# Three-layer feature-interaction network with a three-layer dense head

A Trainium2 kernel in raw Bass, and a series of changes to it. Each change is traced through the code, then its result is given.

The kernel gathers 40 embeddings of 16 values for 512 rows in four tiles of 128 rows, splits them into three bf16 parts and turns them into `x0s`. Each tile runs 160 slots: in each slot the tensor engine computes one four-field block of layer 2 into a rotating PSUM bank, and the vector engine ("Y") or the scalar and pool engines ("Z") scale it by `x0t` and accumulate it. Between blocks the tensor engine prepares layer 1 of the next chunk with `rotated` and `layer1`, and uses bank `MISC` for one small job after another, each numbered by `s_misc` and released by `s_took`. Layer 3 works on the contracted sums in `gsb`, and a dense head follows after the last tile. The pool, scalar, vector and tensor engines walk the same slot numbering, and counting semaphores, most of them started at `BASE` = 64 or one below, order the hand-overs of the tile loop.

## The inputs

The reference program's inputs, by name, type and shape:

~~~text
dense_ctx: float32 [512, 16]
ids: int32 [512, 40]
tbl_0: float32 [125000, 16]
tbl_1: float32 [1250, 16]
tbl_2: float32 [125000, 16]
tbl_3: float32 [1250, 16]
tbl_4: float32 [125000, 16]
tbl_5: float32 [1250, 16]
tbl_6: float32 [1000, 16]
tbl_7: float32 [125000, 16]
tbl_8: float32 [1250, 16]
tbl_9: float32 [1000, 16]
tbl_10: float32 [1000, 16]
tbl_11: float32 [1000, 16]
tbl_12: float32 [12500, 16]
tbl_13: float32 [1250, 16]
tbl_14: float32 [1000, 16]
tbl_15: float32 [1000, 16]
tbl_16: float32 [1250, 16]
tbl_17: float32 [1000, 16]
tbl_18: float32 [125000, 16]
tbl_19: float32 [1250, 16]
tbl_20: float32 [1250, 16]
tbl_21: float32 [125000, 16]
tbl_22: float32 [125000, 16]
tbl_23: float32 [125000, 16]
tbl_24: float32 [1000, 16]
tbl_25: float32 [1250, 16]
tbl_26: float32 [12500, 16]
tbl_27: float32 [125000, 16]
tbl_28: float32 [1250, 16]
tbl_29: float32 [1250, 16]
tbl_30: float32 [12500, 16]
tbl_31: float32 [125000, 16]
tbl_32: float32 [1000, 16]
tbl_33: float32 [1250, 16]
tbl_34: float32 [1000, 16]
tbl_35: float32 [1000, 16]
tbl_36: float32 [125000, 16]
tbl_37: float32 [125000, 16]
tbl_38: float32 [1250, 16]
tbl_39: float32 [125000, 16]
W_top1: float32 [400, 512]
b_top1: float32 [512]
W_top2: float32 [512, 256]
b_top2: float32 [256]
W_top3: float32 [256, 1]
L0_rec_k0: float32 [128, 40, 40]
L0_rec_k1: float32 [128, 128, 40]
L0_rec_k2: float32 [128, 128, 40]
~~~

## The kernel

This version passes the check below.

~~~python
from contextlib import ExitStack
import concourse.bass as bass
from concourse import mybir
F32 = mybir.dt.float32
F32R = mybir.dt.float32r
BF16 = mybir.dt.bfloat16
I32 = mybir.dt.int32
ALU = mybir.AluOpType
ACT = mybir.ActivationFunctionType
AX = mybir.AxisListType
B = 512
M = 40
D = 16
H = 128
DENSE = 16
N1, N2 = 512, 256
P = 128
TILES = B // P
CH = 512
CHUNKS = D * P // CH
GB = P // D
NG = CH // P
TG = NG * CHUNKS
DT = 8
PARTS = 3
XK = PARTS * M
SHIFTS = M // 2 + 1
S_IN = P // M
KP = S_IN * M
K1B = SHIFTS // S_IN
P1_RING = 4
R = 4
BLOCKS = M // R
SLOTS = NG * BLOCKS
TSLOTS = CHUNKS * SLOTS
SHARE_GATHERING, SHARE_REST = "YZYZYZYZYZ", "ZYZYZZYZYZ"
GATHERING = 8
GATHER_AT = [m * 5 // 2 for m in range(M)]
BLK_BANKS = 4
TMP_RING = 4
ACC = 2
AT_U1, AT_PICK = 1, 8
AT_V = [3 + 4 * i for i in range(K1B)]
MM_LAG = 4
AT_X1 = 36
AT_G = 5
AT_FINAL = 3
AT_TURN = (36, 39)
AT_SPLIT = 26
AT_L3 = 26
L3_STEP = 5
AT_L3_END = AT_L3 + M // L3_STEP
FIRST = 32
WARM = 30
LAG = 2 * GB
BASE = 64
def share(k):
    return (SHARE_GATHERING if k % TSLOTS < GATHERING * BLOCKS else SHARE_REST)[k % BLOCKS]
def count(kind, k):
    if k < 0:
        return count(kind, k + TSLOTS) - count(kind, TSLOTS - 1)
    return sum(share(x) == kind for x in range(k + 1))
def adds(k):
    if k < 0:
        return adds(k + TSLOTS) - adds(TSLOTS - 1)
    return sum(share(x) == "Z" and not first_of(x) for x in range(k + 1))
def first_of(k):
    return share(k) not in [share(x) for x in range(k // BLOCKS * BLOCKS, k)]
NY, NZ, NADD = count("Y", TSLOTS - 1), count("Z", TSLOTS - 1), adds(TSLOTS - 1)
def misc_items(q, last):
    items = [(AT_G + BLOCKS * n, "G", n) for n in range(NG)]
    if not (last and q == CHUNKS - 1):
        items += [(AT_U1, "U1", 0), (AT_PICK, "PICK", 0)]
    if q == CHUNKS - 2 and not last:
        items += [(at, "T", i) for i, at in enumerate(AT_TURN)]
    return sorted(items)
MISC0 = 2
NMISC = sum(len(misc_items(q, False)) for q in range(CHUNKS))
assert NADD % TMP_RING == 0 and TSLOTS % BLK_BANKS == 0 and CHUNKS * K1B % P1_RING == 0
def misc_of(q, what, i, last):
    before = sum(len(misc_items(x, last)) for x in range(q))
    return before + [x[1:] for x in misc_items(q, last)].index((what, i))
def build(nc, t_):
    ctx = ExitStack()
    with ctx:
        def sb(name, shape, dt=F32):
            return ctx.enter_context(nc.sbuf_tensor(name, shape, dt))
        ids_now = sb("ids_now", [P, M], I32)
        emb = sb("emb", [P, M * D])
        rest = sb("rest", [P, D, M])
        parts = sb("parts", [P, D, XK], BF16)
        x0s = sb("x0s", [XK, CHUNKS * CH], BF16)
        x0t = sb("x0t", [P, 2, NG, M])
        u1 = sb("u1", [KP, CH])
        p1 = sb("p1", [KP, P1_RING, CH])
        x1h = sb("x1h", [H, 2, CH], F32R)
        x1l = sb("x1l", [H, 2, CH], F32R)
        acc = sb("acc", [P, 2, ACC + R, H])
        tmp_z = sb("tmp_z", [P, TMP_RING, R, H])
        x2t = sb("x2t", [P, 2, H])
        diag = sb("diag", [P, 2, GB, M + 1])
        mask = sb("mask", [P, GB])
        gsb = sb("gsb", [H, M + 1, P + LAG])
        k1h = sb("k1h", [H, M, H], F32R)
        k1l = sb("k1l", [H, M, H], F32R)
        k1raw = sb("k1raw", [H, M, H])
        k2w = sb("k2w", [H, M, H])
        k0w = sb("k0w", [KP, K1B, H])
        k0_turned = sb("k0_turned", [KP, K1B * H])
        rot = sb("rot", [XK, (K1B + 1) * KP], BF16)
        pick = sb("pick", [XK, M], BF16)
        ident_b = sb("ident_b", [P, P], BF16)
        ROT_N = (K1B + 1) * KP
        consts = sb("consts", [P, ROT_N + M + P])
        z1 = sb("z1", [P, B])
        z2 = sb("z2", [P, LAG + B])
        z3 = sb("z3", [P, LAG + B])
        dense = sb("dense", [DENSE, B])
        w1 = sb("w1", [P, 3, N1])
        w1d = sb("w1d", [DENSE, N1])
        w2 = sb("w2", [P, N1 // P, N2])
        w3 = sb("w3", [P, N2 // P])
        b1 = sb("b1", [P, N1 // P])
        b2 = sb("b2", [P, N2 // P])
        h1 = sb("h1", [P, N1 // P, B])
        h2 = sb("h2", [P, N2 // P, B])
        y = sb("y", [1, B])
        ps = ctx.enter_context(nc.psum_tensor("ps", [P, 8, CH], F32))
        ACC1, VB, MISC = 4, 5, 7
        L3_BANK = VB + 1
        H1_BANKS, H2_BANKS, Y_BANK = (ACC1, VB, VB + 1, 0), (1, 2), 3
        def sem(name):
            return ctx.enter_context(nc.semaphore(name))
        s_ids = sem("s_ids")
        s_const = sem("s_const")
        s_k0 = sem("s_k0")
        s_k1 = sem("s_k1")
        s_mask = sem("s_mask")
        s_tail = sem("s_tail")
        s_first = sem("s_first")
        s_gather = sem("s_gather")
        s_out = sem("s_out")
        s_sel = sem("s_sel")
        s_k1h = sem("s_k1h")
        s_k1l = sem("s_k1l")
        s_k0w = sem("s_k0w")
        s_zero = sem("s_zero")
        s_turned = sem("s_turned")
        s_x0s = sem("s_x0s")
        s_h1_ps, s_h1, s_h2_ps, s_h2, s_y_ps, s_y = (sem(x) for x in ("s_h1_ps", "s_h1", "s_h2_ps", "s_h2", "s_y_ps", "s_y"))
        s_part0 = sem("s_part0")
        s_rest = sem("s_rest")
        s_part1 = sem("s_part1")
        s_parts = sem("s_parts")
        s_misc = sem("s_misc")
        s_took = sem("s_took")
        s_v = sem("s_v")
        s_p1 = sem("s_p1")
        s_mm1 = sem("s_mm1")
        s_x1h = sem("s_x1h")
        s_x1l = sem("s_x1l")
        s_z1 = sem("s_z1")
        s_blk = sem("s_blk")
        s_y4 = sem("s_y4")
        s_z4 = sem("s_z4")
        s_add = sem("s_add")
        s_x2t = sem("s_x2t")
        s_diag = sem("s_diag")
        s_l3 = sem("s_l3")
        s_z3 = sem("s_z3")
        s_z2 = sem("s_z2")
        passed = sem("passed")
        def wait_alone(eng, s, value):
            eng.wait_ge(s, value)
            eng.sem_inc(passed, 1)
        def misc_count(t, q, what, i, last):
            return t * NMISC + (BASE + MISC0 + misc_of(q, what, i, last) + 1)
        def gathered(t):
            return t * (M * 16) + (M - FIRST) * 16
        def split_range(part):
            return (slice(0, FIRST), slice(FIRST, M), slice(0, M))[part]
        def tile_loop(eng, body):
            with eng.Fori(0, TILES - 1) as t:
                body(t, False)
            body(TILES - 1, True)
        block = ctx.enter_context(nc.Block())
        @block.sync
        def _(sp):
            def load(out, name, s):
                sp.dma_start(out, t_[name]).then_inc(s, 16)
            sp.dma_start(ids_now[:, :], t_["ids"][0:P, :]).then_inc(s_ids, 16)
            load(consts[:, :], "consts", s_const)
            load(k0w[:, :, :], "k0_straight", s_k0)
            load(k0_turned[:, :], "k0_turned", s_k0)
            load(mask[:, :], "mask", s_mask)
            load(k1raw[:, :, :], "k1", s_k1)
            load(k2w[:, :, :], "k2", s_tail)
            sp.dma_start(w1[:, :, :], t_["W_top1"][0:3 * P, :].rearrange("(k p) n -> p k n", p=P)
                         ).then_inc(s_tail, 16)
            sp.dma_start(w1d[:, :], t_["W_top1"][3 * P:3 * P + DENSE, :]).then_inc(s_tail, 16)
            sp.dma_start(w2[:, :, :], t_["W_top2"].rearrange("(k p) n -> p k n", p=P)).then_inc(s_tail, 16)
            load(w3[:, :], "w3", s_tail)
            load(b1[:, :], "b1", s_tail)
            load(b2[:, :], "b2", s_tail)
            load(dense[:, :], "dense", s_tail)
            sp.wait_ge(s_first, FIRST * 16)
            with sp.Fori(1, TILES) as t:
                sp.wait_ge(s_gather, t * (M * 16) - FIRST * 16)
                sp.dma_start(ids_now[:, :], t_["ids"][bass.ds(t * P, P), :]).then_inc(s_ids, 16)
            sp.wait_ge(s_y, 1)
            sp.dma_start(t_["out"], y[:, :]).then_inc(s_out, 16)
            sp.wait_ge(s_out, 16)
        @block.gpsimd
        def _(pool):
            pool.sem_inc(s_add, BASE)
            def gather(m, s):
                nc.gpsimd.indirect_dma_start(
                    emb[:, m * D:(m + 1) * D], None, t_[f"tbl_{m}"],
                    bass.IndirectOffsetOnAxis(ap=ids_now[:, m:m + 1], axis=0)).then_inc(s, 16)
            def tile(t, last):
                for k in range(TSLOTS):
                    if share(k) == "Z" and not first_of(k):
                        n = k // BLOCKS
                        wait_alone(pool, s_z4, t * NZ + (BASE + count("Z", k)))
                        wait_alone(pool, s_add, t * NADD + (BASE + adds(k) - 1))
                        nc.gpsimd.tensor_tensor(acc[:, n % 2, ACC:, :], acc[:, n % 2, ACC:, :],
                                                tmp_z[:, (adds(k) - 1) % TMP_RING, :, :],
                                                ALU.add).then_inc(s_add, 1)
                    if not last and k in GATHER_AT:
                        if k == 0:
                            wait_alone(pool, s_ids, (t + 2) * 16)
                            wait_alone(pool, s_rest, t + (BASE + 1))
                        gather(GATHER_AT.index(k), s_gather)
            pool.wait_ge(s_ids, 16)
            for m in range(M):
                gather(m, s_first if m < FIRST else s_gather)
            tile_loop(pool, tile)
        @block.scalar
        def _(act):
            for s in (s_took, s_x1h, s_z4, s_z2, s_z3):
                act.sem_inc(s, BASE)
            for s in (s_part0, s_part1):
                act.sem_inc(s, BASE - 1)
            act.wait_ge(s_const, 16)
            nc.scalar.copy(rot[:, :], consts[0:XK, 0:ROT_N])
            nc.scalar.copy(pick[:, :], consts[0:XK, ROT_N:ROT_N + M])
            nc.scalar.copy(ident_b[:, :], consts[:, ROT_N + M:ROT_N + M + P]).then_inc(s_sel, 1)
            act.wait_ge(s_k1, 16)
            for i in range(5):
                m = slice(i * M // 5, (i + 1) * M // 5)
                nc.scalar.copy(k1h[:, m, :], k1raw[:, m, :]).then_inc(s_k1h, 1)
            emb_dm = emb[:, :].rearrange("p (m d) -> p d m", m=M)
            x0_db = x0s[:, :].rearrange("p (b d) -> p d b", d=D)
            def split0(t, part=2):
                act.wait_ge(s_gather, gathered(t)) if part else act.wait_ge(s_first, FIRST * 16)
                m = split_range(part)
                nc.scalar.copy(parts[:, :, m], emb_dm[:, :, m]).then_inc(s_part0, 1)
            def split1(t, part=2):
                act.wait_ge(s_rest, t + (BASE + min(part, 1)))
                m = split_range(part)
                nc.scalar.copy(parts[:, :, M + m.start:M + m.stop], rest[:, :, m]).then_inc(s_part1, 1)
            def took_turned(i, bank, b, s):
                nc.scalar.copy(x0_db[:, i * DT:(i + 1) * DT, b],
                               ps[0:XK, bank, :].bitcast(BF16)[:, 0:DT * P].rearrange("p (d b) -> p d b", d=DT)[:, :, b]
                               ).then_inc(s, 1)
            def took_u1(c, value):
                wait_alone(act, s_p1, c * K1B + BASE)
                act.wait_ge(s_misc, value)
                nc.scalar.copy(u1[:, :], ps[0:KP, MISC, :]).then_inc(s_took, 1)
            def took_pick(slot, diag_value, value):
                wait_alone(act, s_diag, diag_value)
                act.wait_ge(s_misc, value)
                nc.scalar.copy(x0t[:, slot, :, :],
                               ps[:, MISC, 0:NG * M].rearrange("p (n m) -> p n m", m=M)).then_inc(s_took, 1)
            def contracted(place):
                nc.scalar.copy(gsb[:, :, place * GB:(place + 1) * GB].rearrange("p m b -> p b m"),
                               ps[:, MISC, 0:GB * (M + 1)].rearrange("p (b m) -> p b m", b=GB)).then_inc(s_took, 1)
            def lead_x1(c, slot):
                wait_alone(act, s_blk, (c - 1) * SLOTS + BASE)
                act.wait_ge(s_mm1, (c + 1) * K1B + BASE)
                nc.scalar.copy(x1h[:, slot, :], ps[:, ACC1, :]).then_inc(s_x1h, 1)
            def tile(t, last):
                for k in range(TSLOTS):
                    q, s = divmod(k, SLOTS)
                    c = t * CHUNKS + q
                    g, n, b = k // BLOCKS, s // BLOCKS, k % BLOCKS
                    if share(k) == "Z":
                        wait_alone(act, s_blk, t * TSLOTS + (BASE + k + 1))
                        if first_of(k):
                            wait_alone(act, s_x2t, t * TG + (BASE + g))
                            out = acc[:, g % 2, ACC:, :]
                        else:
                            wait_alone(act, s_add, t * NADD + (BASE + adds(k) - TMP_RING))
                            out = tmp_z[:, (adds(k) - 1) % TMP_RING, :, :]
                        for r in range(R):
                            m = R * b + r
                            last_ = nc.scalar.activation(out[:, r, :], ps[:, k % BLK_BANKS, r * H:(r + 1) * H],
                                                         ACT.Copy, scale=x0t[:, q % 2, n, m:m + 1])
                        last_.then_inc(s_z4, 1)
                    if q == CHUNKS - 2 and not last:
                        if s == AT_SPLIT:
                            split0(t + 1)
                        if s == AT_SPLIT + 4:
                            split1(t + 1)
                    if q == CHUNKS - 1 and s == AT_L3_END and not last:
                        act.wait_ge(s_l3, t + (BASE + 1))
                        nc.scalar.copy(z3[:, bass.ds(t * P, P)], ps[:, L3_BANK, 0:P]).then_inc(s_z3, 1)
                        nc.scalar.copy(z2[:, bass.ds(t * P, P)], gsb[:, M, 0:P]).then_inc(s_z2, 1)
                    if s == AT_X1 and not (last and q == CHUNKS - 1):
                        lead_x1(c + 1, (q + 1) % 2)
                    for at, what, i in misc_items(q, last):
                        if at != s:
                            continue
                        value = misc_count(t, q, what, i, last)
                        if what == "U1":
                            took_u1(c + 1, value)
                        if what == "PICK":
                            took_pick((q + 1) % 2, c * NG + BASE, value)
                        if what == "T":
                            act.wait_ge(s_misc, value)
                            took_turned(i, MISC, slice(0, P), s_took)
                        if what == "G":
                            wait_alone(act, s_z2, t + (BASE + (g == TG - 1 and not last)))
                            wait_alone(act, s_misc, value)
                            place = g + 1 if last else (g + 1) % TG
                            contracted(place)
            split0(0, 0)
            split1(0, 0)
            split0(0, 1)
            split1(0, 1)
            for i in range(D // DT):
                act.wait_ge(s_turned, i + 1)
                took_turned(i, i, slice(0, CH // D), s_x0s)
            took_u1(0, BASE + 1)
            took_pick(0, BASE, BASE + 2)
            for i in range(D // DT):
                took_turned(i, i, slice(CH // D, P), s_x0s)
            lead_x1(0, 0)
            tile_loop(act, tile)
            end = misc_count(TILES - 1, CHUNKS - 1, "G", NG - 1, True)
            act.wait_ge(s_misc, end + 1)
            contracted(TG + 1)
            act.wait_ge(s_took, end + 1)
            nc.scalar.copy(z2[:, (TILES - 1) * P:], gsb[:, M, :]).then_inc(s_z2, 1)
            act.wait_ge(s_misc, end + 2)
            nc.scalar.copy(z3[:, (TILES - 1) * P:], ps[:, MISC, 0:P + LAG]).then_inc(s_z3, 1)
            act.wait_ge(s_tail, 8 * 16)
            for i in range(N1 // P):
                act.wait_ge(s_h1_ps, i + 1)
                nc.scalar.activation(h1[:, i, :], ps[:, H1_BANKS[i], :], ACT.Relu, bias=b1[:, i:i + 1]).then_inc(s_h1, 1)
            for i in range(N2 // P):
                act.wait_ge(s_h2_ps, i + 1)
                nc.scalar.activation(h2[:, i, :], ps[:, H2_BANKS[i], :], ACT.Relu, bias=b2[:, i:i + 1]).then_inc(s_h2, 1)
            act.wait_ge(s_y_ps, 1)
            nc.scalar.copy(y[:, :], ps[0:1, Y_BANK, :]).then_inc(s_y, 1)
        @block.vector
        def _(dve):
            for s in (s_p1, s_x1l, s_z1, s_y4, s_x2t, s_diag):
                dve.sem_inc(s, BASE)
            for s in (s_rest, s_parts):
                dve.sem_inc(s, BASE - 1)
            for buf in (acc[:, 1, :, :], diag[:, 1, :, 0:M], gsb[:, :, 0:GB]):
                nc.vector.memset(buf, 0.0).then_inc(s_zero, 1)
            dve.wait_ge(s_mask, 16)
            for i in range(2):
                nc.vector.tensor_copy(diag[:, i, :, M], mask[:, :]).then_inc(s_zero, 1)
            dve.wait_ge(s_zero, 5)
            dve.wait_ge(s_k0, 32)
            k0_flat = k0w[:, :, :].rearrange("p k o -> p (k o)")
            nc.vector.tensor_tensor(k0_flat, k0_flat, k0_turned[:, :], ALU.add).then_inc(s_k0w, 1)
            for i in range(5):
                m = slice(i * M // 5, (i + 1) * M // 5)
                dve.wait_ge(s_k1h, i + 1)
                nc.vector.tensor_tensor(k1l[:, m, :], k1raw[:, m, :], k1h[:, m, :].bitcast(F32),
                                        ALU.subtract).then_inc(s_k1l, 1)
            emb_dm = emb[:, :].rearrange("p (m d) -> p d m", m=M)
            def split_rest(t, part=2):
                dve.wait_ge(s_part0, t + (BASE + min(part, 1)))
                m = split_range(part)
                nc.vector.tensor_tensor(rest[:, :, m], emb_dm[:, :, m], parts[:, :, m], ALU.subtract).then_inc(s_rest, 1)
            def split2(t, part=2):
                dve.wait_ge(s_part1, t + (BASE + min(part, 1)))
                m = split_range(part)
                nc.vector.tensor_tensor(parts[:, :, 2 * M + m.start:2 * M + m.stop], rest[:, :, m],
                                        parts[:, :, M + m.start:M + m.stop], ALU.subtract).then_inc(s_parts, 1)
            def pairs(c, q, i, u1_value):
                at = K1B * q + i
                wait_alone(dve, s_v, c * K1B + (BASE + i + 1))
                wait_alone(dve, s_mm1, c * K1B + (BASE + i + 1 - P1_RING))
                if i == 0:
                    wait_alone(dve, s_took, u1_value)
                nc.vector.tensor_tensor(p1[:, at % P1_RING, :], u1[:, :], ps[0:KP, VB + at % 2, :],
                                        ALU.mult).then_inc(s_p1, 1)
            def rest_x1(c, slot, cols):
                wait_alone(dve, s_x1h, c + (BASE + 1))
                nc.vector.tensor_tensor(x1l[:, slot, :], ps[:, ACC1, :], x1h[:, slot, :].bitcast(F32),
                                        ALU.subtract).then_inc(s_x1l, 1)
                nc.vector.tensor_reduce(z1[:, cols], ps[:, ACC1, :].rearrange("p (b d) -> p b d", d=D),
                                        AX.X, ALU.add).then_inc(s_z1, 1)
            def final(t, g, contracted):
                slot = (g - 1) % 2
                k = g * BLOCKS - 1
                wait_alone(dve, s_y4, t * (R * NY) + (BASE + R * count("Y", k)))
                wait_alone(dve, s_add, t * NADD + (BASE + adds(k)))
                wait_alone(dve, s_misc, contracted)
                nc.vector.tensor_reduce(x2t[:, slot, :], acc[:, slot, :, :].rearrange("p r h -> p h r"),
                                        AX.X, ALU.add).then_inc(s_x2t, 1)
            def tile(t, last):
                for k in range(TSLOTS):
                    q, s = divmod(k, SLOTS)
                    c = t * CHUNKS + q
                    g, n, b = k // BLOCKS, s // BLOCKS, k % BLOCKS
                    def contracted(x):
                        if x >= 0:
                            return misc_count(t, (x + 1) // NG, "G", (x + 1) % NG, last)
                        return misc_count(t - 1, (x + 1 + TG) // NG, "G", (x + 1 + TG) % NG, False)
                    if share(k) == "Y":
                        wait_alone(dve, s_blk, t * TSLOTS + (BASE + k + 1))
                        done = BASE + R * (count("Y", k) - 1)
                        if first_of(k):
                            wait_alone(dve, s_x2t, t * TG + (BASE + g))
                        for r in range(R):
                            m = R * b + r
                            out = acc[:, g % 2, r % ACC, :]
                            src = ps[:, k % BLK_BANKS, r * H:(r + 1) * H]
                            factor = x0t[:, q % 2, n, m:m + 1]
                            if first_of(k) and r < ACC:
                                nc.vector.tensor_scalar(out, src, factor, None, ALU.mult).then_inc(s_y4, 1)
                            else:
                                wait_alone(dve, s_y4, t * (R * NY) + (done + r - ACC + 1))
                                nc.vector.scalar_tensor_tensor(out=out, in0=src, scalar=factor, in1=out,
                                                               op0=ALU.mult, op1=ALU.add).then_inc(s_y4, 1)
                    if b == AT_FINAL:
                        final(t, g, contracted(g - 3))
                    if b == AT_G:
                        wait_alone(dve, s_misc, contracted(g - 2))
                        wait_alone(dve, s_blk, t * TSLOTS + (BASE + q * SLOTS + 1))
                        nc.vector.tensor_tensor(diag[:, g % 2, :, 0:M],
                                                x0t[:, q % 2, n, :].unsqueeze(1).to_broadcast([P, GB, M]),
                                                mask[:, :].unsqueeze(2).to_broadcast([P, GB, M]),
                                                ALU.mult).then_inc(s_diag, 1)
                    if not (last and q == CHUNKS - 1):
                        for i in range(K1B):
                            if s == AT_V[i] + 1:
                                pairs(c + 1, (q + 1) % CHUNKS, i, misc_count(t, q, "U1", 0, last))
                        if s == AT_X1 + 1:
                            rest_x1(c + 1, (q + 1) % 2, bass.ds((c + 1) * (CH // D), CH // D) if not last
                                    else slice((c + 1) * (CH // D), (c + 2) * (CH // D)))
                    if q == CHUNKS - 2 and not last:
                        if s == AT_SPLIT + 2:
                            split_rest(t + 1)
                        if s == AT_SPLIT + 6:
                            split2(t + 1)
            for part in range(2):
                split_rest(0, part)
                split2(0, part)
            for i in range(K1B):
                pairs(0, 0, i, BASE + 1)
            rest_x1(0, 0, slice(0, CH // D))
            tile_loop(dve, tile)
            final(TILES - 1, TG, misc_count(TILES - 1, (TG - 2) // NG, "G", (TG - 2) % NG, True))
        @block.tensor
        def _(pe):
            for s in (s_misc, s_v, s_mm1, s_blk, s_l3):
                pe.sem_inc(s, BASE)
            def bank_free(value):
                pe.wait_ge(s_took, value - 1)
            def turn(i, bank, s):
                out = ps[0:XK, bank, :].bitcast(BF16)
                for d in range(DT):
                    last = nc.tensor.transpose(out[:, d * P:(d + 1) * P], parts[:, i * DT + d, :], ident_b[:, :])
                last.then_inc(s, 1)
            def three_copies(q, value):
                bank_free(value)
                nc.tensor.matmul(ps[0:KP, MISC, :], rot[:, K1B * KP:(K1B + 1) * KP], x0s[:, q * CH:(q + 1) * CH],
                                 start=True, stop=True).then_inc(s_misc, 1)
            def turn_back(q, value):
                bank_free(value)
                for n in range(NG):
                    col = q * CH + n * P
                    last = nc.tensor.matmul(ps[:, MISC, n * M:(n + 1) * M], x0s[:, col:col + P], pick[:, :],
                                            start=True, stop=True)
                last.then_inc(s_misc, 1)
            def rotated(c, q, i):
                pe.wait_ge(s_p1, c * K1B + (BASE + i - 1))
                nc.tensor.matmul(ps[0:KP, VB + (K1B * q + i) % 2, :], rot[:, i * KP:(i + 1) * KP],
                                 x0s[:, q * CH:(q + 1) * CH], start=True, stop=True).then_inc(s_v, 1)
            def layer1(c, q, i):
                if i == 0:
                    pe.wait_ge(s_z1, c + BASE)
                pe.wait_ge(s_p1, c * K1B + (BASE + i + 1))
                nc.tensor.matmul(ps[:, ACC1, :], k0w[:, i, :], p1[:, (K1B * q + i) % P1_RING, :],
                                 start=(i == 0), stop=(i == K1B - 1)).then_inc(s_mm1, 1)
            def contract(g, x2t_value, diag_value, value):
                pe.wait_ge(s_x2t, x2t_value)
                pe.wait_ge(s_diag, diag_value)
                bank_free(value)
                nc.tensor.matmul(ps[:, MISC, 0:GB * (M + 1)], x2t[:, (g - 1) % 2, :],
                                 diag[:, (g - 1) % 2, :, :].rearrange("p b m -> p (b m)"),
                                 start=True, stop=True).then_inc(s_misc, 1)
            def layer3(bank, n, fields):
                for m in fields:
                    mm = nc.tensor.matmul(ps[:, bank, 0:n], k2w[:, m, :], gsb[:, m, 0:n],
                                          start=(m == 0), stop=(m == M - 1))
                return mm
            def tile(t, last):
                for k in range(TSLOTS):
                    q, s = divmod(k, SLOTS)
                    c = t * CHUNKS + q
                    g, n, b = k // BLOCKS, s // BLOCKS, k % BLOCKS
                    if s == 0:
                        pe.wait_ge(s_x1l, c + (BASE + 1))
                    old = k - BLK_BANKS
                    if share(old) == "Y":
                        pe.wait_ge(s_y4, t * (R * NY) + (BASE + R * count("Y", old)))
                    else:
                        pe.wait_ge(s_z4, t * NZ + (BASE + count("Z", old)))
                    cols = slice(n * P, (n + 1) * P)
                    for i, (x_, w_) in enumerate(((x1h, k1h), (x1h, k1l), (x1l, k1h))):
                        mm = nc.tensor.matmul(ps[:, k % BLK_BANKS, :], x_[:, q % 2, cols],
                                              w_[:, R * b:R * (b + 1), :].rearrange("p m o -> p (m o)"),
                                              start=(i == 0), stop=(i == 2))
                    mm.then_inc(s_blk, 1)
                    if not (last and q == CHUNKS - 1):
                        nq = (q + 1) % CHUNKS
                        for i in range(K1B):
                            if s == AT_V[i]:
                                if q == 0 and i == 0:
                                    pe.wait_ge(s_z3, t + BASE)
                                rotated(c + 1, nq, i)
                            if s == AT_V[i] + MM_LAG:
                                layer1(c + 1, nq, i)
                    if q == CHUNKS - 1 and AT_L3 <= s < AT_L3_END and not last:
                        if s == AT_L3:
                            pe.wait_ge(s_p1, (c + 1) * K1B + (BASE + K1B - 1))
                            pe.wait_ge(s_took, misc_count(t, q, "G", (AT_L3 - 1) // BLOCKS, last))
                        mm = layer3(L3_BANK, P, range((s - AT_L3) * L3_STEP, (s - AT_L3 + 1) * L3_STEP))
                        if s == AT_L3_END - 1:
                            mm.then_inc(s_l3, 1)
                    for at, what, i in misc_items(q, last):
                        if at != s:
                            continue
                        value = misc_count(t, q, what, i, last)
                        if what == "U1":
                            three_copies((q + 1) % CHUNKS, value)
                        if what == "PICK":
                            turn_back((q + 1) % CHUNKS, value)
                        if what == "T":
                            pe.wait_ge(s_parts, t + (BASE + 2))
                            bank_free(value)
                            turn(i, MISC, s_misc)
                        if what == "G":
                            contract(g, t * TG + (BASE + g + 1), t * TG + (BASE + g), value)
            pe.wait_ge(s_sel, 1)
            pe.wait_ge(s_part0, BASE)
            for i in range(WARM):
                nc.tensor.matmul(ps[0:KP, L3_BANK, :], rot[:, 0:KP], rot[:, 0:CH], start=True, stop=True)
            pe.wait_ge(s_parts, BASE + 1)
            for i in range(D // DT):
                turn(i, i, s_turned)
            pe.wait_ge(s_x0s, D // DT)
            three_copies(0, BASE + 1)
            rotated(0, 0, 0)
            turn_back(0, BASE + 2)
            rotated(0, 0, 1)
            pe.wait_ge(s_k0w, 1)
            for i in range(K1B):
                layer1(0, 0, i)
                if i + 2 < K1B:
                    rotated(0, 0, i + 2)
            pe.wait_ge(s_x0s, 2 * (D // DT))
            pe.wait_ge(s_k1l, 5)
            pe.wait_ge(s_zero, 5)
            pe.wait_ge(s_tail, 8 * 16)
            pe.wait_ge(s_took, BASE + MISC0)
            tile_loop(pe, tile)
            end = misc_count(TILES - 1, CHUNKS - 1, "G", NG - 1, True)
            pe.wait_ge(s_z1, BASE + TILES * CHUNKS)
            pe.wait_ge(s_z3, BASE + TILES - 1)
            def top1(i, k, start=False, stop=False):
                w, z = ((w1[:, 0, :], z1[:, :]), (w1[:, 1, :], z2[:, LAG:]), (w1[:, 2, :], z3[:, LAG:]),
                        (w1d[:, :], dense[:, :]))[k]
                return nc.tensor.matmul(ps[:, H1_BANKS[i], :], w[:, i * P:(i + 1) * P], z, start=start, stop=stop)
            for i in range(2):
                top1(i, 0, start=True)
                top1(i, 3)
            contract(TG, BASE + TILES * TG + 1, BASE + TILES * TG, end + 1)
            top1(2, 0, start=True)
            top1(2, 3)
            pe.wait_ge(s_took, end + 1)
            layer3(MISC, P + LAG, range(M)).then_inc(s_misc, 1)
            pe.wait_ge(s_y4, BASE + TILES * R * NY)
            pe.wait_ge(s_z4, BASE + TILES * NZ)
            top1(3, 0, start=True)
            top1(3, 3)
            pe.wait_ge(s_z2, BASE + TILES)
            for i in range(N1 // P):
                top1(i, 1)
            pe.wait_ge(s_z3, BASE + TILES)
            for i in range(N1 // P):
                top1(i, 2, stop=True).then_inc(s_h1_ps, 1)
            for i in range(N2 // P):
                for k in range(N1 // P):
                    pe.wait_ge(s_h1, k + 1)
                    mm = nc.tensor.matmul(ps[:, H2_BANKS[i], :], w2[:, k, i * P:(i + 1) * P], h1[:, k, :],
                                          start=(k == 0), stop=(k == N1 // P - 1))
                mm.then_inc(s_h2_ps, 1)
            for k in range(N2 // P):
                pe.wait_ge(s_h2, k + 1)
                mm = nc.tensor.matmul(ps[0:1, Y_BANK, :], w3[:, k:k + 1], h2[:, k, :],
                                      start=(k == 0), stop=(k == N2 // P - 1))
            mm.then_inc(s_y_ps, 1)
def lay_out(inputs):
    import numpy as np
    a = {f"tbl_{m}": inputs[f"tbl_{m}"] for m in range(M)}
    a["ids"] = inputs["ids"]
    a["dense"] = inputs["dense_ctx"].T
    k0 = inputs["L0_rec_k0"].transpose(1, 2, 0)
    straight = np.zeros((KP, K1B, H), k0.dtype)
    turned = np.zeros((KP, K1B, H), k0.dtype)
    fields = np.arange(M)
    for s in range(SHIFTS):
        k, i = divmod(s, S_IN)
        other = (fields + s) % M
        straight[i * M:(i + 1) * M, k] = k0[fields, other]
        if 0 < s < M // 2:
            turned[i * M:(i + 1) * M, k] = k0[other, fields]
    a["k0_straight"] = straight
    a["k0_turned"] = turned.reshape(KP, K1B * H)
    a["k1"] = inputs["L0_rec_k1"].transpose(1, 2, 0)
    a["k2"] = inputs["L0_rec_k2"].transpose(1, 2, 0)
    a["W_top1"] = inputs["W_top1"]
    a["W_top2"] = inputs["W_top2"]
    a["w3"] = inputs["W_top3"].reshape(N2 // P, P).T
    a["b1"] = inputs["b_top1"].reshape(N1 // P, P).T
    a["b2"] = inputs["b_top2"].reshape(N2 // P, P).T
    m_of = np.arange(XK) % M
    rows = np.arange(KP)
    shift = [(rows % M + k * S_IN + rows // M) % M for k in range(K1B)] + [rows % M]
    consts = np.zeros((P, (K1B + 1) * KP + M + P), np.float32)
    consts[0:XK, 0:(K1B + 1) * KP] = m_of[:, None] == np.concatenate(shift)[None, :]
    consts[0:XK, (K1B + 1) * KP:(K1B + 1) * KP + M] = m_of[:, None] == fields[None, :]
    consts[:, (K1B + 1) * KP + M:] = np.eye(P)
    a["consts"] = consts
    a["mask"] = (np.arange(P)[:, None] // D == np.arange(GB)[None, :]).astype(np.float32)
    return {k: np.ascontiguousarray(v) for k, v in a.items()}
def kernel(**inputs):
    import numpy as np
    import concourse.bacc as bacc
    from concourse.bass_utils import run_bass_kernel_spmd
    nc = bacc.Bacc("TRN2", target_bir_lowering=False, num_devices=1)
    laid = lay_out({k: np.asarray(v) for k, v in inputs.items()})
    tensors = {k: nc.dram_tensor(f"in_{k}", v.shape, mybir.dt.from_np(v.dtype), kind="ExternalInput").ap()
               for k, v in laid.items()}
    out = nc.dram_tensor("out_y", (B, 1), F32, kind="ExternalOutput").ap()
    tensors["out"] = out.rearrange("b o -> o b")
    build(nc, tensors)
    r = run_bass_kernel_spmd(nc, [{f"in_{k}": v for k, v in laid.items()}], core_ids=[0])
    return r.results[0]["out_y"]
~~~

## The check

Each version is built for the chip and then run in the instruction-level simulator with its race detector on. The run must end, and the outputs must be finite and agree with the reference within bounds. A version can fail by a data race (a PSUM bank conflict among them), a semaphore race, a deadlock, NaN or inf, wrong values, a read of memory that it has not written, or a refusal by the build. The simulator fills memory that was never written with NaN and refuses most reads of bytes that still belong to an earlier tile.

## Change 1, to the kernel above

~~~diff
--- before.py
+++ after.py
@@ -122,8 +122,9 @@
         w3 = sb("w3", [P, N2 // P])
         b1 = sb("b1", [P, N1 // P])
         b2 = sb("b2", [P, N2 // P])
-        h1 = sb("h1", [P, N1 // P, B])
-        h2 = sb("h2", [P, N2 // P, B])
+        top = k1raw[:, :, :].rearrange("p m o -> p (m o)")
+        h1 = top[:, 0:N1 // P * B].rearrange("p (i b) -> p i b", b=B)
+        h2 = top[:, N1 // P * B:(N1 + N2) // P * B].rearrange("p (i b) -> p i b", b=B)
         y = sb("y", [1, B])
         ps = ctx.enter_context(nc.psum_tensor("ps", [P, 8, CH], F32))
         ACC1, VB, MISC = 4, 5, 7
@@ -144,6 +145,8 @@
         s_k1h = sem("s_k1h")
         s_k1l = sem("s_k1l")
         s_k0w = sem("s_k0w")
+        s_k0h = sem("s_k0h")
+        s_k0l = sem("s_k0l")
         s_zero = sem("s_zero")
         s_turned = sem("s_turned")
         s_x0s = sem("s_x0s")
@@ -156,6 +159,8 @@
         s_took = sem("s_took")
         s_v = sem("s_v")
         s_p1 = sem("s_p1")
+        s_p1h = sem("s_p1h")
+        s_p1l = sem("s_p1l")
         s_mm1 = sem("s_mm1")
         s_x1h = sem("s_x1h")
         s_x1l = sem("s_x1l")
~~~

The change drops the separate `h1` and `h2` buffers, makes them views into `k1raw`, and declares four new semaphores that nothing uses. Two things are to be checked: whether every read of `k1raw` that fills `k1h` and `k1l` is ordered before the first write of `h1`, and whether the two views stay disjoint and inside the `M * H` columns of `k1raw`.

The scalar engine reads `k1raw` in five copies, each raising `s_k1h`. The vector engine reads it in five subtractions; each waits for its copy through `dve.wait_ge(s_k1h, i + 1)` and raises `s_k1l`. The tensor engine runs `pe.wait_ge(s_k1l, 5)` before its tile loop, and after that loop its `top1(i, 2, stop=True)` matmuls raise `s_h1_ps`. The first write of `h1` stands behind `act.wait_ge(s_h1_ps, i + 1)`. So all ten reads have ended before that write, and the load that fills `k1raw` ended earlier, at `act.wait_ge(s_k1, 16)`.

`top` has 40 * 128 = 5120 columns. `h1` takes `N1 // P * B` = 4 * 512 of them, columns 0 to 2047. `h2` runs from 2048 up to `(N1 + N2) // P * B` = 6 * 512 = 3072, which is 2 * 512 columns. The views are disjoint and 2048 columns stay free. Both rearrange into runs of 512, the shape that the activations write and the matmuls read.

Verdict: it passes the check.

Result: the version passed the check.

## Change 2, on top of change 1

~~~diff
--- before.py
+++ after.py
@@ -34,20 +34,20 @@
 SLOTS = NG * BLOCKS
 TSLOTS = CHUNKS * SLOTS
 SHARE_GATHERING, SHARE_REST = "YZYZYZYZYZ", "ZYZYZZYZYZ"
-GATHERING = 8
+GATHERING = 12
 GATHER_AT = [m * 5 // 2 for m in range(M)]
-BLK_BANKS = 4
+BLK_BANKS = 5
 TMP_RING = 4
 ACC = 2
-AT_U1, AT_PICK = 1, 8
-AT_V = [3 + 4 * i for i in range(K1B)]
-MM_LAG = 4
-AT_X1 = 36
-AT_G = 5
-AT_FINAL = 3
-AT_TURN = (36, 39)
-AT_SPLIT = 26
-AT_L3 = 26
+AT_U1, AT_PICK = 1, 11
+AT_V = [2 + 4 * i for i in range(K1B)]
+MM_LAG = 6
+AT_X1 = 35
+AT_G = 7
+AT_FINAL, AT_DIAG = 3, 5
+AT_TURN = (33, 35)
+AT_SPLIT = 22
+AT_L3 = 29
 L3_STEP = 5
 AT_L3_END = AT_L3 + M // L3_STEP
 FIRST = 32
@@ -127,9 +127,10 @@
         h2 = top[:, N1 // P * B:(N1 + N2) // P * B].rearrange("p (i b) -> p i b", b=B)
         y = sb("y", [1, B])
         ps = ctx.enter_context(nc.psum_tensor("ps", [P, 8, CH], F32))
-        ACC1, VB, MISC = 4, 5, 7
-        L3_BANK = VB + 1
-        H1_BANKS, H2_BANKS, Y_BANK = (ACC1, VB, VB + 1, 0), (1, 2), 3
+        ACC1, VB, MISC = 5, 6, 7
+        L3_BANK = VB
+        FIRST_VB = (VB, 2)
+        H1_BANKS, H2_BANKS, Y_BANK = (ACC1, VB, 0, 1), (2, 3), 4
         def sem(name):
             return ctx.enter_context(nc.semaphore(name))
         s_ids = sem("s_ids")
@@ -145,8 +146,6 @@
         s_k1h = sem("s_k1h")
         s_k1l = sem("s_k1l")
         s_k0w = sem("s_k0w")
-        s_k0h = sem("s_k0h")
-        s_k0l = sem("s_k0l")
         s_zero = sem("s_zero")
         s_turned = sem("s_turned")
         s_x0s = sem("s_x0s")
@@ -159,8 +158,6 @@
         s_took = sem("s_took")
         s_v = sem("s_v")
         s_p1 = sem("s_p1")
-        s_p1h = sem("s_p1h")
-        s_p1l = sem("s_p1l")
         s_mm1 = sem("s_mm1")
         s_x1h = sem("s_x1h")
         s_x1l = sem("s_x1l")
@@ -388,13 +385,13 @@
                 m = split_range(part)
                 nc.vector.tensor_tensor(parts[:, :, 2 * M + m.start:2 * M + m.stop], rest[:, :, m],
                                         parts[:, :, M + m.start:M + m.stop], ALU.subtract).then_inc(s_parts, 1)
-            def pairs(c, q, i, u1_value):
+            def pairs(c, q, i, u1_value, bank=VB):
                 at = K1B * q + i
                 wait_alone(dve, s_v, c * K1B + (BASE + i + 1))
                 wait_alone(dve, s_mm1, c * K1B + (BASE + i + 1 - P1_RING))
                 if i == 0:
                     wait_alone(dve, s_took, u1_value)
-                nc.vector.tensor_tensor(p1[:, at % P1_RING, :], u1[:, :], ps[0:KP, VB + at % 2, :],
+                nc.vector.tensor_tensor(p1[:, at % P1_RING, :], u1[:, :], ps[0:KP, bank, :],
                                         ALU.mult).then_inc(s_p1, 1)
             def rest_x1(c, slot, cols):
                 wait_alone(dve, s_x1h, c + (BASE + 1))
@@ -437,7 +434,7 @@
                                                                op0=ALU.mult, op1=ALU.add).then_inc(s_y4, 1)
                     if b == AT_FINAL:
                         final(t, g, contracted(g - 3))
-                    if b == AT_G:
+                    if b == AT_DIAG:
                         wait_alone(dve, s_misc, contracted(g - 2))
                         wait_alone(dve, s_blk, t * TSLOTS + (BASE + q * SLOTS + 1))
                         nc.vector.tensor_tensor(diag[:, g % 2, :, 0:M],
@@ -460,7 +457,7 @@
                 split_rest(0, part)
                 split2(0, part)
             for i in range(K1B):
-                pairs(0, 0, i, BASE + 1)
+                pairs(0, 0, i, BASE + 1, FIRST_VB[i % 2])
             rest_x1(0, 0, slice(0, CH // D))
             tile_loop(dve, tile)
             final(TILES - 1, TG, misc_count(TILES - 1, (TG - 2) // NG, "G", (TG - 2) % NG, True))
@@ -486,9 +483,9 @@
                     last = nc.tensor.matmul(ps[:, MISC, n * M:(n + 1) * M], x0s[:, col:col + P], pick[:, :],
                                             start=True, stop=True)
                 last.then_inc(s_misc, 1)
-            def rotated(c, q, i):
-                pe.wait_ge(s_p1, c * K1B + (BASE + i - 1))
-                nc.tensor.matmul(ps[0:KP, VB + (K1B * q + i) % 2, :], rot[:, i * KP:(i + 1) * KP],
+            def rotated(c, q, i, bank=VB, banks=1):
+                pe.wait_ge(s_p1, c * K1B + (BASE + i + 1 - banks))
+                nc.tensor.matmul(ps[0:KP, bank, :], rot[:, i * KP:(i + 1) * KP],
                                  x0s[:, q * CH:(q + 1) * CH], start=True, stop=True).then_inc(s_v, 1)
             def layer1(c, q, i):
                 if i == 0:
@@ -537,7 +534,7 @@
                                 layer1(c + 1, nq, i)
                     if q == CHUNKS - 1 and AT_L3 <= s < AT_L3_END and not last:
                         if s == AT_L3:
-                            pe.wait_ge(s_p1, (c + 1) * K1B + (BASE + K1B - 1))
+                            pe.wait_ge(s_p1, (c + 1) * K1B + (BASE + K1B))
                             pe.wait_ge(s_took, misc_count(t, q, "G", (AT_L3 - 1) // BLOCKS, last))
                         mm = layer3(L3_BANK, P, range((s - AT_L3) * L3_STEP, (s - AT_L3 + 1) * L3_STEP))
                         if s == AT_L3_END - 1:
@@ -565,14 +562,14 @@
                 turn(i, i, s_turned)
             pe.wait_ge(s_x0s, D // DT)
             three_copies(0, BASE + 1)
-            rotated(0, 0, 0)
+            rotated(0, 0, 0, FIRST_VB[0], 2)
             turn_back(0, BASE + 2)
-            rotated(0, 0, 1)
+            rotated(0, 0, 1, FIRST_VB[1], 2)
             pe.wait_ge(s_k0w, 1)
             for i in range(K1B):
                 layer1(0, 0, i)
                 if i + 2 < K1B:
-                    rotated(0, 0, i + 2)
+                    rotated(0, 0, i + 2, FIRST_VB[i % 2], 2)
             pe.wait_ge(s_x0s, 2 * (D // DT))
             pe.wait_ge(s_k1l, 5)
             pe.wait_ge(s_zero, 5)
~~~

The change gives blocks five PSUM banks and the loop's rotations one, moves the slot schedule and late banks, sets `GATHERING` to 12, and removes unused semaphores. Two things are to be checked: whether the last readers of bank 0 are ordered before `top1(2, 0, start=True)`, and whether each use of bank `VB` by `rotated` or `layer3` waits until its previous contents are read.

In the last tile block 155 is the last in bank 0, as 155 % 5 is 0. Index 5 of `SHARE_REST` is "Z", so the scalar engine reads it and raises `s_z4`. Block 159 is a "Z" with an add, and the pool awaits `s_z4` at 64 + 4 * 84 = 400, the full count, before adding. The closing `final` awaits that add at `s_add` 64 + 4 * 68 = 336 and brings `s_x2t` to 129. `contract(TG, BASE + TILES * TG + 1, BASE + TILES * TG, end + 1)` awaits 129 ahead of `top1(2, 0, start=True)`, so bank 0 is read out.

In the loop `rotated` has `banks=1` and awaits `s_p1` at `c * K1B` + 64 + i: every earlier `pairs` has ended, so bank 6 has been read. At startup banks 6 and 2 alternate, and `banks` = 2 waits for the `pairs` two back, the reader of the same bank. `layer3` starts at slot 29, after the seventh rotation at 26, and awaits all seven `pairs`. The next rotation into bank 6 awaits `s_z3`, raised by the copy that reads it.

Verdict: it passes the check.

Result: the version passed the check.

## Change 3, to the kernel above

~~~diff
--- before.py
+++ after.py
@@ -28,13 +28,13 @@
 S_IN = P // M
 KP = S_IN * M
 K1B = SHIFTS // S_IN
-P1_RING = 4
+P1_RING = 2
 R = 4
 BLOCKS = M // R
 SLOTS = NG * BLOCKS
 TSLOTS = CHUNKS * SLOTS
 SHARE_GATHERING, SHARE_REST = "YZYZYZYZYZ", "ZYZYZZYZYZ"
-GATHERING = 8
+GATHERING = 12
 GATHER_AT = [m * 5 // 2 for m in range(M)]
 BLK_BANKS = 4
 TMP_RING = 4
~~~

The change halves the `p1` ring to two slots and lets the gathering share pattern cover twelve groups instead of eight. Two things are to be checked: whether `layer1` can always raise `s_mm1` to the value `pairs` awaits before reusing a `p1` slot, and whether the new `NADD` keeps the `tmp_z` ring and the `s_add` counts aligned from tile to tile.

`pairs` awaits `s_mm1` at `c * K1B + (BASE + i + 1 - P1_RING)`, now i - 1 above the chunk's start, so `layer1` i - 2, the last reader of that slot, has ended. On the tensor queue `layer1` i - 2 stands, for i from 2 on, at slot 7 + 4(i - 2) = 4i - 1 and, for i = 0 and 1, among the layers of the chunk before, ahead of `rotated` i at 4i + 3, whose result `pairs` needs anyway. At startup `layer1(0, 0, i)` precedes the rotation of i + 2 and awaits no later `pairs` than i; the first two waits, 63 and 64, are met by `BASE`. The 28 indices of a tile are even, so the slots alternate across tiles. The count is always reachable.

Twelve groups with five "Z" and four with six give `NZ` = 84; less one first block in each of 16 groups, `NADD` = 68 = 17 * 4. Slot `(adds(k) - 1) % TMP_RING` therefore continues across the tile edge. The scalar engine awaits `s_add` at `t * NADD + (BASE + adds(k) - TMP_RING)`, the add that emptied the same slot, and the pool adds 68 per tile. The counts match.

Verdict: it passes the check.

Result: the version passed the check.

## Change 4, to the kernel above

~~~diff
--- before.py
+++ after.py
@@ -39,15 +39,15 @@
 BLK_BANKS = 4
 TMP_RING = 4
 ACC = 2
-AT_U1, AT_PICK = 1, 8
-AT_V = [3 + 4 * i for i in range(K1B)]
-MM_LAG = 4
-AT_X1 = 36
-AT_G = 5
-AT_FINAL = 3
-AT_TURN = (36, 39)
-AT_SPLIT = 26
-AT_L3 = 26
+AT_U1, AT_PICK = 1, 11
+AT_V = [2 + 4 * i for i in range(K1B)]
+MM_LAG = 6
+AT_X1 = 35
+AT_G = 7
+AT_FINAL, AT_DIAG = 3, 5
+AT_TURN = (33, 35)
+AT_SPLIT = 22
+AT_L3 = 28
 L3_STEP = 5
 AT_L3_END = AT_L3 + M // L3_STEP
 FIRST = 32
~~~

The change moves most slot positions of the schedule, raises `MM_LAG` to 6, and defines `AT_DIAG` without using it. Two things are to be checked: whether the "G" item whose `s_took` count `layer3` awaits at `AT_L3` is issued earlier on the tensor queue, and whether `took_turned` overwrites `x0s` only after the current tile's last reads of it.

With `AT_G` = 7 the "G" items stand at slots 7, 17, 27 and 37. The `layer3` wait at slot 28 names item (28 - 1) // 10 = 2, slot 27, so its `contract` is on the tensor queue one slot earlier. The scalar engine takes that item at its own slot 27, needing the item's `s_misc` count and `s_z2` at t + 64, the latter supplied by `BASE` and the earlier tiles because g = 14 is not `TG - 1`. The wait can be met.

At q = 2 the tensor engine reads `x0s` for chunk 3: `three_copies` at slot 1, `rotated` at slots 2 to 26, `turn_back` at 11. The "T" items stand at 33 and 35, and `took_turned` waits for the `s_misc` count of its `turn`. The Trainium skill's page "TensorE: Matmul & The Clock Gate" states that matmuls complete in program order and that a transpose is a matmul, so those reads have ended. The next read, `three_copies(0)` at slot 1 of q = 3, calls `bank_free`, which needs both "T" copies in `s_took`. The embedding splits at 22, 24, 26 and 28 precede slot 33.

Verdict: it passes the check.

Result: the version passed the check.

## Change 5, on top of change 4

~~~diff
--- before.py
+++ after.py
@@ -34,7 +34,7 @@
 SLOTS = NG * BLOCKS
 TSLOTS = CHUNKS * SLOTS
 SHARE_GATHERING, SHARE_REST = "YZYZYZYZYZ", "ZYZYZZYZYZ"
-GATHERING = 8
+GATHERING = 12
 GATHER_AT = [m * 5 // 2 for m in range(M)]
 BLK_BANKS = 4
 TMP_RING = 4
@@ -432,7 +432,7 @@
                                                                op0=ALU.mult, op1=ALU.add).then_inc(s_y4, 1)
                     if b == AT_FINAL:
                         final(t, g, contracted(g - 3))
-                    if b == AT_G:
+                    if b == AT_DIAG:
                         wait_alone(dve, s_misc, contracted(g - 2))
                         wait_alone(dve, s_blk, t * TSLOTS + (BASE + q * SLOTS + 1))
                         nc.vector.tensor_tensor(diag[:, g % 2, :, 0:M],
~~~

The change sets `GATHERING` to 12 and has the vector engine build `diag` at `AT_DIAG`, two slots before the tensor engine's `AT_G`. Two things are to be checked: whether `contracted(g - 2)` covers the last `contract` that reads the `diag` half being overwritten, and whether `NADD` under the new shares keeps `tmp_z` slots and `s_add` counts aligned across tiles.

At group g the vector engine overwrites `diag[:, g % 2, :, 0:M]` after awaiting `contracted(g - 2)`, which counts "G" item g - 1. That `contract` reads half (g - 2) % 2, the same as g % 2. The half's next reader, `contract` g + 1, awaits `s_diag` at g + 1 above the tile's start, after this write. For g = 0 in the first tile the formula gives 66, the count after the two startup items. The awaited `contract` stands at slot 10(g - 1) + 7 and the write at 10g + 5, eight slots later; its `s_x2t` and `s_diag` waits are met by `final` g - 1 and the `diag` of g - 2, both earlier on the vector queue, and its `bank_free` asks for the copies of earlier items. The wait covers the reader and closes no circle.

The first twelve groups hold five "Z" each and the last four hold six: `NZ` = 60 + 24 = 84, and `NADD` = 84 - 16 = 68. As 68 % 4 is 0, `(adds(k) - 1) % TMP_RING` names in every tile the slot that add number t * 68 + adds(k) would take in one running count. Scalar and pool engines use the same `NZ` and `NADD`, so `s_z4` and `s_add` stay aligned.

Verdict: it passes the check.

Result: the version passed the check.

## Change 6, on top of change 5

~~~diff
--- before.py
+++ after.py
@@ -432,7 +432,7 @@
                                                                op0=ALU.mult, op1=ALU.add).then_inc(s_y4, 1)
                     if b == AT_FINAL:
                         final(t, g, contracted(g - 3))
-                    if b == AT_DIAG:
+                    if b == AT_G:
                         wait_alone(dve, s_misc, contracted(g - 2))
                         wait_alone(dve, s_blk, t * TSLOTS + (BASE + q * SLOTS + 1))
                         nc.vector.tensor_tensor(diag[:, g % 2, :, 0:M],
~~~

The change moves the vector engine's building of `diag` from slot `AT_DIAG` back to slot `AT_G`, with `GATHERING` left at 12. Two things are to be checked: whether each `contract` waits only on `s_diag` and `s_x2t` counts that the vector engine can reach without it, and whether `took_pick` overwrites an `x0t` half only after its last `diag` and block reads.

`contract` g, at slot 10g + 7, awaits `s_x2t` at t * 16 + 64 + g + 1 and `s_diag` at t * 16 + 64 + g. The first is raised by `final` at vector slot 10g + 3, the second by the `diag` of group g - 1 at slot 10(g - 1) + 7. `final` awaits `contracted(g - 3)`, item g - 2; the `diag` of g - 1 awaits item g - 2 too. The blocks they need were issued before slot 10g + 7. Neither count depends on `contract` g itself.

`took_pick` for chunk c + 1 overwrites the `x0t` half of chunk c - 1. It awaits `s_diag` at `c * NG + BASE`, all four `diag` builds of every chunk before c. For the scalar engine's own block reads, the tensor engine at slot 11 of chunk c awaits `s_z4` for the block at slot 7, a "Z" in both patterns, which counts every "Z" of chunk c - 1. For the vector engine's reads, the tensor engine at slot 10 of chunk c awaits `s_y4` for the block at slot 6, a "Y" in both patterns, which counts every "Y" of chunk c - 1. `turn_back` follows at slot 11 and raises the `s_misc` count that `took_pick` awaits. Both kinds of read have ended.

Verdict: it passes the check.

Result: the version passed the check.

## Change 7, on top of change 5

~~~diff
--- before.py
+++ after.py
@@ -34,7 +34,7 @@
 SLOTS = NG * BLOCKS
 TSLOTS = CHUNKS * SLOTS
 SHARE_GATHERING, SHARE_REST = "YZYZYZYZYZ", "ZYZYZZYZYZ"
-GATHERING = 12
+GATHERING = 8
 GATHER_AT = [m * 5 // 2 for m in range(M)]
 BLK_BANKS = 4
 TMP_RING = 4
@@ -47,7 +47,7 @@
 AT_FINAL, AT_DIAG = 3, 5
 AT_TURN = (33, 35)
 AT_SPLIT = 22
-AT_L3 = 28
+AT_L3 = 27
 L3_STEP = 5
 AT_L3_END = AT_L3 + M // L3_STEP
 FIRST = 32
~~~

The change returns `GATHERING` to 8 and starts the in-loop third layer one slot earlier, at `AT_L3 = 27`. Two things are to be checked: whether the "G" item whose `s_took` count `layer3` awaits at its first slot is issued before that wait on the tensor queue, and whether `pairs` has finished reading bank `L3_BANK` when `layer3` first writes it.

With `AT_G` = 7 and ten slots per group, the "G" items stand at slots 7, 17, 27 and 37. At slot 27 of q = 3 the tensor engine reaches `if s == AT_L3:` and awaits `s_took` for item (27 - 1) // 10 = 2, the one at slot 27. In the body of a slot the `layer3` part comes before `for at, what, i in misc_items(q, last):`, so the `contract` of that item is still behind the wait.

That item is number 24, from 0, of the 26 in a tile, so `s_took` must cover 25 while only 24 have been issued. The scalar engine passes block 27, already issued, and stops in its "G" branch at `wait_alone(act, s_misc, value)` for the same number. Only the blocked `contract` raises `s_misc` to it, and only that scalar copy raises `s_took` to it. The circle is closed.

For bank 6, the odd rotations 1, 3 and 5 of chunk 0 use it, and the `s_p1` wait asks for six `pairs`, indices 0 to 5. Those reads are over, but the queue never gets past the next line.

Verdict: it deadlocks.

Result: the version deadlocked.

~~~text
DeadlockException: Deadlock detected!
simulate(): machine quiescent with 25 timeline(s) still parked — deadlock:
  Core 0: PE waits for ACT, ACT waits for PE.
  The program has branches, so an instruction said to be still to come may never run.
  Core 0: PE is stuck at I-8668 (Matmult, kernel.py:503): s_took (Sem127) is 90 and must be >= 91. ACT I-1443 (TensorCopy, kernel.py:269) adds 1 on each pass of its loop, and ACT is stuck in that loop at I-2631; 48 more instructions would add to it.
  Core 0: ACT is stuck at I-2631 (EventSemaphore, just before kernel.py:276): s_misc (Sem126) is 90 and must be >= 91. PE I-7395 (Matmult, kernel.py:475) adds 1 on each pass of its loop, and PE is stuck in that loop at I-8668; 49 more instructions would add to it.
[cut]
~~~

## Change 8, on top of change 2

~~~diff
--- before.py
+++ after.py
@@ -562,9 +562,9 @@
                 turn(i, i, s_turned)
             pe.wait_ge(s_x0s, D // DT)
             three_copies(0, BASE + 1)
-            rotated(0, 0, 0, FIRST_VB[0], 2)
+            rotated(0, 0, 0)
             turn_back(0, BASE + 2)
-            rotated(0, 0, 1, FIRST_VB[1], 2)
+            rotated(0, 0, 1)
             pe.wait_ge(s_k0w, 1)
             for i in range(K1B):
                 layer1(0, 0, i)
@@ -587,12 +587,12 @@
                 top1(i, 0, start=True)
                 top1(i, 3)
             contract(TG, BASE + TILES * TG + 1, BASE + TILES * TG, end + 1)
+            pe.wait_ge(s_y4, BASE + TILES * R * NY)
+            pe.wait_ge(s_z4, BASE + TILES * NZ)
             top1(2, 0, start=True)
             top1(2, 3)
             pe.wait_ge(s_took, end + 1)
             layer3(MISC, P + LAG, range(M)).then_inc(s_misc, 1)
-            pe.wait_ge(s_y4, BASE + TILES * R * NY)
-            pe.wait_ge(s_z4, BASE + TILES * NZ)
             top1(3, 0, start=True)
             top1(3, 3)
             pe.wait_ge(s_z2, BASE + TILES)
~~~

The change lets the first two startup `rotated` calls take the default bank and wait, and moves the `s_y4` and `s_z4` waits ahead of `top1(2, 0, start=True)`. Two things are to be checked: whether each startup `pairs` call reads the bank its `rotated` call wrote, and whether the moved waits can be met by work that does not depend on later tensor instructions.

The defaults of `rotated` are `bank=VB`, bank 6, and `banks=1`. `rotated(0, 0, 0)` writes bank 6, which `pairs` i = 0 reads as `FIRST_VB[0]`. `rotated(0, 0, 1)` awaits `s_p1` at 65 and also writes bank 6. The vector engine still runs `pairs(0, 0, i, BASE + 1, FIRST_VB[i % 2])`, so `pairs` i = 1 reads partitions 0 to 119 of bank 2. By then the tensor engine can have written only banks 0 and 1 in `turn`, 5 in `layer1`, 6 in the warm-up and rotations, and 7 for `MISC`. The first write of bank 2 is the rotation of i = 3. It follows `layer1(0, 0, i)` at i = 1, which awaits 66, the increment of this same `pairs`. The read always comes first.

The moved waits ask for 64 + 4 * 4 * 76 = 1280 on `s_y4` and 64 + 4 * 84 = 400 on `s_z4`, raised by the tile loops from blocks already issued, so they hold.

The startup product thus takes PSUM that the kernel has not yet written; on a chip it would multiply leftover data into layer 1.

Verdict: it reads memory that it has not written, or goes out of bounds.

Result: the version read memory that it had not written, or went out of bounds.

~~~text
RuntimeError: Attempt to read data for psum tensor ps (id: 1) accessed memory that's uninitialized
~~~
